# Winograd block products for the QKV projection, with a new step pipeline, a DRAM spill of the residual, and resized SBUF and PSUM pools

A Trainium2 kernel in Tile, reviewed for correctness before it was run.

## The reference

~~~python
import numpy as np
import jax
import jax.numpy as jnp
def _softmax(x, axis=-1):
    return jax.nn.softmax(x, axis=axis)
def _gelu(x):
    return jax.nn.gelu(x, approximate=True)
def _silu(x):
    return jax.nn.silu(x)
def _sigmoid(x):
    return jax.nn.sigmoid(x)
def _layernorm(x, axis=-1, eps=1e-5):
    m = jnp.mean(x, axis=axis, keepdims=True)
    v = jnp.var(x, axis=axis, keepdims=True)
    return (x - m) / jnp.sqrt(v + eps)
def _scatter_add(tgt, idx, src, axis=0):
    return tgt.at[idx].add(src)
def _segment_sum(src, seg, n):
    return jax.ops.segment_sum(src, seg, n)
kernel_name = 'mk_adj_preln_d2_adj_512_4bbcff'
def setup_inputs(seed: int = 0):
    np.random.seed(seed)
    _w = jnp.asarray
    def _rec_inputs():
        import jax
        import jax.numpy as jnp
        _gk = jax.random.key(seed)
        x = -0.0003929 + 0.9999 * jax.random.normal(jax.random.fold_in(_gk, 1), (128, 128, 512), jnp.float32)
        _w = (1.0 + jnp.arange(128, dtype=jnp.float32)) ** -0.5
        _w = _w / _w.mean()
        _pij = jnp.clip(0.0625 * _w[:, None] * _w[None, :], 0.0, 1.0)
        _a = jax.random.uniform(jax.random.fold_in(_gk, 2), (128, 128)) < _pij
        _a = jnp.logical_or(_a, jnp.eye(128, dtype=bool))
        _af = _a.astype(jnp.float32)
        _af = _af * jax.random.uniform(jax.random.fold_in(_gk, 3), (128, 128), jnp.float32, 0.05, 1)
        adj = _af
        return x, adj
    x, adj = _rec_inputs()
    def _L0_gnn_setup():
        import jax, jax.numpy as jnp
        import numpy as np
        B, N, D, O = (8, 4096, 512, 512)
        key = jax.random.key(seed)
        k1, k2, k3, k4 = jax.random.split(key, 4)
        x = jax.random.normal(k1, (B, N, D), dtype=jnp.float32)
        adj = jax.random.uniform(k2, (N, N), dtype=jnp.float32)
        weight = jax.random.normal(k3, (D, O), dtype=jnp.float32) * 0.02
        bias = jax.random.normal(k4, (O,), dtype=jnp.float32) * 0.02
        return {'x': x, 'adj': adj, 'weight': weight, 'bias': bias}
    _L0_gnn_all = _L0_gnn_setup()
    _L0_gnn_in = {k: v for k, v in _L0_gnn_all.items() if k in ('weight', 'bias', )}
    del _L0_gnn_all
    def _L1_gnn_setup():
        import jax, jax.numpy as jnp
        import numpy as np
        B, N, D, H = (16, 1025, 512, 8)
        LN_EPS = 1e-05
        def _make_mask(key, n):
            n_proto = n - 1
            adj = jax.random.bernoulli(key, 0.03, (n_proto, n_proto)).astype(jnp.float32)
            adj = jnp.clip(adj + adj.T + jnp.eye(n_proto, dtype=jnp.float32), 0.0, 1.0)
            mask = jnp.zeros((n, n), dtype=jnp.float32)
            mask = mask.at[0, :].set(1.0).at[:, 0].set(1.0)
            mask = mask.at[1:, 1:].set(adj)
            return mask
        key = jax.random.key(seed)
        ks = jax.random.split(key, 7)
        s = 1.0 / np.sqrt(D)
        return {'x': jax.random.normal(ks[0], (B, N, D), dtype=jnp.float32), 'w_qkv': jax.random.uniform(ks[1], (D, 3 * D), dtype=jnp.float32, minval=-s, maxval=s), 'w_proj': jax.random.uniform(ks[2], (D, D), dtype=jnp.float32, minval=-s, maxval=s), 'b_proj': jnp.zeros((D,), dtype=jnp.float32), 'ln_gamma': jnp.ones((D,), dtype=jnp.float32), 'ln_beta': jnp.zeros((D,), dtype=jnp.float32), 'attn_mask': _make_mask(ks[3], N)}
    _L1_gnn_all = _L1_gnn_setup()
    _L1_gnn_in = {k: v for k, v in _L1_gnn_all.items() if k in ('w_qkv', 'w_proj', 'b_proj', 'ln_gamma', 'ln_beta', )}
    del _L1_gnn_all
    return {
        "x": x,
        "adj": adj,
        "L0_gnn_weight": _L0_gnn_in["weight"],
        "L0_gnn_bias": _L0_gnn_in["bias"],
        "L1_gnn_w_qkv": _L1_gnn_in["w_qkv"],
        "L1_gnn_w_proj": _L1_gnn_in["w_proj"],
        "L1_gnn_b_proj": _L1_gnn_in["b_proj"],
        "L1_gnn_ln_gamma": _L1_gnn_in["ln_gamma"],
        "L1_gnn_ln_beta": _L1_gnn_in["ln_beta"],
    }
def reference(x, adj, L0_gnn_weight, L0_gnn_bias, L1_gnn_w_qkv, L1_gnn_w_proj, L1_gnn_b_proj, L1_gnn_ln_gamma, L1_gnn_ln_beta):
    import jax
    import jax.numpy as jnp
    def _L0_gnn_ref(x, adj, weight, bias):
        import jax, jax.numpy as jnp
        import numpy as np
        B, N, D, O = (8, 4096, 512, 512)
        y = jnp.einsum('nm,bmd->bnd', adj, x)
        out = jnp.einsum('bnd,do->bno', y, weight) + bias
        return out
    def _L1_gnn_ref(x, w_qkv, w_proj, b_proj, ln_gamma, ln_beta, attn_mask):
        import jax, jax.numpy as jnp
        import numpy as np
        B, N, D, H = (16, 1025, 512, 8)
        LN_EPS = 1e-05
        def _make_mask(key, n):
            n_proto = n - 1
            adj = jax.random.bernoulli(key, 0.03, (n_proto, n_proto)).astype(jnp.float32)
            adj = jnp.clip(adj + adj.T + jnp.eye(n_proto, dtype=jnp.float32), 0.0, 1.0)
            mask = jnp.zeros((n, n), dtype=jnp.float32)
            mask = mask.at[0, :].set(1.0).at[:, 0].set(1.0)
            mask = mask.at[1:, 1:].set(adj)
            return mask
        b, n, d = x.shape
        hd = d // H
        scale = hd ** (-0.5)
        qkv = (x @ w_qkv).reshape(b, n, 3, H, hd).transpose(2, 0, 3, 1, 4)
        q, k, v = (qkv[0], qkv[1], qkv[2])
        attn = jnp.einsum('bhnd,bhmd->bhnm', q, k) * scale
        attn = jnp.where(attn_mask[None, None] == 0, -jnp.inf, attn)
        attn = jax.nn.softmax(attn, axis=-1)
        o = jnp.einsum('bhnm,bhmd->bhnd', attn, v).transpose(0, 2, 1, 3).reshape(b, n, d)
        o = o @ w_proj + b_proj
        mu = jnp.mean(o, axis=-1, keepdims=True)
        var = jnp.mean(jnp.square(o - mu), axis=-1, keepdims=True)
        ln = (o - mu) * jax.lax.rsqrt(var + LN_EPS) * ln_gamma + ln_beta
        return o + ln
    h = jnp.maximum(_layernorm(x, axis=-1), 0.0)
    x = x + _L0_gnn_ref(h, adj, L0_gnn_weight, L0_gnn_bias)
    h = jnp.maximum(_layernorm(x, axis=-1), 0.0)
    x = x + _L1_gnn_ref(h, L1_gnn_w_qkv, L1_gnn_w_proj, L1_gnn_b_proj, L1_gnn_ln_gamma, L1_gnn_ln_beta, adj)
    return x
~~~

## The kernel before

This version passed the check below.

~~~python
from contextlib import ExitStack
import concourse.bass as bass
import concourse.tile as tile
from concourse import mybir
from concourse.masks import make_identity
from concourse._compat import with_exitstack
F32 = mybir.dt.float32
AF = mybir.ActivationFunctionType
ALU = mybir.AluOpType
AX = mybir.AxisListType
P = 128
EPS = 1e-5
MASKED = 1e30
@with_exitstack
def kernel_body(
    ctx: ExitStack,
    tc: tile.TileContext,
    x: bass.AP,
    adj: bass.AP,
    w0: bass.AP,
    b0: bass.AP,
    w_qkv: bass.AP,
    w_proj: bass.AP,
    b_proj: bass.AP,
    gamma: bass.AP,
    beta: bass.AP,
    out: bass.AP,
):
    nc = tc.nc
    B, N, D = x.shape
    H = 8
    HD = D // H
    C = D // P
    G = 4
    Q, R = 4, 32
    assert N == P and HD * 2 == P and B % G == 0
    scale = HD ** -0.5
    const = ctx.enter_context(tc.tile_pool(name="const", bufs=1))
    work = ctx.enter_context(tc.tile_pool(name="work", bufs=2))
    stat = ctx.enter_context(tc.tile_pool(name="stat", bufs=4))
    dram = ctx.enter_context(tc.tile_pool(name="dram", bufs=3, space=bass.MemoryType.DRAM))
    psum = ctx.enter_context(tc.tile_pool(name="psum", bufs=4, space=bass.MemoryType.PSUM))
    ctx.enter_context(tc.manual_schedule())
    X, H0, YT, X1, H1, H1T, QKT, V, S, PT, OT, O, ST0, ST1, STO = ({} for _ in range(15))
    def mm_psum(name):
        return psum.tile([P, 512], F32, tag="mm", name=name)
    def load(i):
        X[i] = work.tile([P, D], F32, name="x", bufs=5)
        nc.sync.dma_start(out=X[i], in_=x[i])
    LOAD = 14
    for i in range(2):
        load(i)
    ident = const.tile([P, P], F32)
    make_identity(nc, ident)
    minus_half = const.tile([P, 1], F32)
    nc.vector.memset(minus_half, -0.5)
    adj_sb = const.tile([P, P], F32)
    nc.sync.dma_start(out=adj_sb, in_=adj)
    b0_b = const.tile([P, D], F32)
    nc.sync.dma_start(out=b0_b, in_=b0.partition_broadcast(P))
    w0_sb = const.tile([P, C, D], F32)
    nc.sync.dma_start(out=w0_sb, in_=w0.rearrange("(c p) o -> p c o", p=P))
    wqkv_sb = const.tile([P, C, 3 * D], F32)
    wp_sb = const.tile([P, C, D], F32)
    bp_b = const.tile([P, D], F32)
    gamma_b = const.tile([P, D], F32)
    beta_b = const.tile([P, D], F32)
    def load_layer1():
        nc.sync.dma_start(out=wqkv_sb, in_=w_qkv.rearrange("(c p) o -> p c o", p=P))
        nc.sync.dma_start(out=wp_sb, in_=w_proj.rearrange("(c p) o -> p c o", p=P))
        for t, src in ((bp_b, b_proj), (gamma_b, gamma), (beta_b, beta)):
            nc.sync.dma_start(out=t, in_=src.partition_broadcast(P))
    adjT = const.tile([P, P], F32)
    pa = mm_psum("pa")
    nc.tensor.transpose(pa[:, :P], adj_sb, ident)
    nc.scalar.copy(adjT, pa[:, :P])
    maskb = const.tile([P, P], F32)
    edge = const.tile([P, P], F32)
    some = const.tile([P, 1], F32)
    nc.vector.tensor_scalar(edge, adj_sb, 0.0, None, op0=ALU.not_equal)
    nc.vector.tensor_reduce(some, edge, AX.X, ALU.max)
    nc.vector.reciprocal(some, some)
    nc.vector.tensor_scalar(some, some, 0.0, None, op0=ALU.mult)
    nc.vector.tensor_scalar(edge, edge, 1.0, MASKED, op0=ALU.subtract, op1=ALU.mult)
    nc.vector.tensor_scalar(maskb, edge, some, None, op0=ALU.add)
    def stats_of(src):
        st = stat.tile([P, nc.vector.BN_STATS_DIM], F32, name="st")
        nc.vector.bn_stats(st, src)
        mv = stat.tile([P, nc.vector.BN_AGGR_DIM], F32, name="mv")
        nc.vector.bn_aggr(mv, st)
        ve = stat.tile([P, 1], F32, name="ve")
        nc.vector.tensor_scalar(ve, mv[:, 1:2], EPS, None, op0=ALU.add)
        rs = stat.tile([P, 1], F32, name="rs")
        nc.gpsimd.tensor_tensor(rs, ve, minus_half, op=ALU.pow)
        return mv[:, 0:1], rs
    def exchange(dst, src):
        w = src.shape[2]
        d = dram.tile([P, Q, w], F32, name=f"d{w}")
        nc.sync.dma_start(out=d, in_=src)
        for q in range(Q):
            nc.sync.dma_start(out=dst[q * R:(q + 1) * R, :, :],
                              in_=d[:, q, :].rearrange("(n r) w -> r n w", n=Q))
    def relu_norm(dst, src, mean, rs):
        shift = stat.tile([P, 1], F32, name="shift")
        nc.vector.tensor_scalar(shift, mean, rs, -1.0, op0=ALU.mult, op1=ALU.mult)
        nc.scalar.activation(dst, src, AF.Relu, bias=shift, scale=rs)
    def norm0(i):
        H0[i] = work.tile([P, D], F32, name="h0", bufs=3)
        ST0[i] = stats_of(X[i])
    def norm0_out(i):
        relu_norm(H0[i], X[i], *ST0.pop(i))
        nc.gpsimd.tensor_tensor(X[i], X[i], b0_b, op=ALU.add)
    def mix(i):
        p = mm_psum("pmix")
        for c in range(C):
            nc.tensor.matmul(p[:, c * P:(c + 1) * P], lhsT=H0[i][:, c * P:(c + 1) * P], rhs=adjT,
                             start=True, stop=True)
        YT[i] = work.tile([P, C, P], F32, name="yT")
        nc.scalar.copy(YT[i].rearrange("p c n -> p (c n)"), p)
        del H0[i]
    def layer0(i):
        p = mm_psum("pl0")
        for c in range(C):
            nc.tensor.matmul(p, lhsT=YT[i][:, c, :], rhs=w0_sb[:, c, :], start=(c == 0), stop=(c == C - 1))
        X1[i] = work.tile([P, D], F32, name="x1", bufs=11)
        nc.vector.tensor_tensor(X1[i], p, X[i], op=ALU.add)
        ST1[i] = stats_of(X1[i])
        del X[i], YT[i]
    def norm1_out(i):
        h1 = work.tile([P, Q, C, R], F32, name="h1")
        relu_norm(h1.rearrange("p q c r -> p c q r"), X1[i].rearrange("p (c q r) -> p c q r", c=C, q=Q),
                  *ST1.pop(i))
        H1[i] = work.tile([P, Q, C * R], F32, name="h1x")
        exchange(H1[i], h1.rearrange("p q c r -> p q (c r)"))
        nc.gpsimd.tensor_tensor(X1[i], X1[i], beta_b, op=ALU.add)
    def flip(i):
        g, j = divmod(i, G)
        if j == 0:
            H1T[g] = work.tile([P, C, G, P], F32, name="h1T")
        nc.vector.transpose(H1T[g][:, :, j, :].rearrange("p c (q r) -> p q c r", q=Q),
                            H1.pop(i).rearrange("p q (c r) -> p q c r", c=C))
    def qk(i, k):
        g, m = i // G, 2 * (i % G) + k
        if m == 0:
            QKT[g] = work.tile([P, 2 * C, G, P], F32, name="qkT")
        p = mm_psum("pqk")
        for c in range(C):
            nc.tensor.matmul(p, lhsT=wqkv_sb[:, c, m * P:(m + 1) * P],
                             rhs=H1T[g][:, c, :, :].rearrange("p b n -> p (b n)"),
                             start=(c == 0), stop=(c == C - 1))
        nc.scalar.copy(QKT[g][:, m, :, :].rearrange("p b n -> p (b n)"), p)
    def values(i):
        g, j = divmod(i, G)
        p = mm_psum("pv")
        for c in range(C):
            nc.tensor.matmul(p, lhsT=H1T[g][:, c, j, :], rhs=wqkv_sb[:, c, 2 * D:], start=(c == 0),
                             stop=(c == C - 1))
        V[i] = work.tile([P, D], F32, name="v", bufs=7)
        nc.scalar.copy(V[i], p)
    def scores(i):
        g, j = divmod(i, G)
        ps = [psum.tile([P, C, P], F32, tag="at", name=f"ps{e}") for e in range(2)]
        for c in range(C):
            for e in range(2):
                r = slice(e * HD, (e + 1) * HD)
                nc.tensor.matmul(ps[e][:, c, :], lhsT=QKT[g][r, c, j, :], rhs=QKT[g][r, C + c, j, :],
                                 start=True, stop=True)
        s = S[i] = work.tile([P, 2 * C, P], F32, name="s", bufs=1)
        m4 = maskb.unsqueeze(1).to_broadcast([P, C, P])
        for e in range(2):
            nc.vector.tensor_tensor(s[:, e * C:(e + 1) * C, :], ps[e], m4, op=ALU.add)
    def softmax_shift(i):
        s = S[i]
        mx = stat.tile([P, H], F32, name="mx")
        nc.vector.tensor_reduce(mx, s, AX.X, ALU.max)
        nc.vector.tensor_tensor(s, s, mx.unsqueeze(2).to_broadcast([P, H, P]), op=ALU.subtract)
    def softmax_exp(i):
        nc.scalar.activation(S[i], S[i], AF.Exp, scale=scale)
    def softmax_divide(i):
        s = S[i]
        sm = stat.tile([P, H], F32, name="sm")
        nc.vector.tensor_reduce(sm, s, AX.X, ALU.add)
        nc.vector.reciprocal(sm, sm)
        sq = work.tile([P, Q, H, R], F32, name="sq", bufs=1)
        nc.gpsimd.tensor_tensor(sq, s.rearrange("p h (q r) -> p q h r", q=Q),
                                sm.unsqueeze(1).unsqueeze(3).to_broadcast([P, Q, H, R]), op=ALU.mult)
        S[i] = work.tile([P, Q, H * R], F32, name="sx")
        exchange(S[i], sq.rearrange("p q h r -> p q (h r)"))
    def flip_probs(i):
        PT[i] = work.tile([P, 2 * C, P], F32, name="pT")
        nc.vector.transpose(PT[i].rearrange("p h (q r) -> p q h r", q=Q),
                            S.pop(i).rearrange("p q (h r) -> p q h r", h=H))
    def attend(i):
        p = psum.tile([P, C, P], F32, tag="at", name="po")
        for c in range(C):
            for e in range(2):
                h = (2 * c + e) * HD
                nc.tensor.matmul(p[e * HD:(e + 1) * HD, c, :], lhsT=V[i][:, h:h + HD],
                                 rhs=PT[i][:, e * C + c, :], start=True, stop=True)
        OT[i] = work.tile([P, C, P], F32, name="oT")
        nc.scalar.copy(OT[i], p)
        del V[i], PT[i]
    def project(i):
        p = mm_psum("pp")
        for c in range(C):
            nc.tensor.matmul(p, lhsT=OT[i][:, c, :], rhs=wp_sb[:, c, :], start=(c == 0), stop=(c == C - 1))
        o = O[i] = work.tile([P, D], F32, name="o")
        nc.vector.tensor_tensor(o, p, bp_b, op=ALU.add)
        STO[i] = stats_of(o)
        del OT[i]
    def finish(i):
        o = O.pop(i)
        mean, rs = STO.pop(i)
        t = work.tile([P, D], F32, name="t", bufs=2)
        nc.vector.scalar_tensor_tensor(t, o, mean, gamma_b, op0=ALU.subtract, op1=ALU.mult)
        nc.gpsimd.tensor_tensor(o, o, X1[i], op=ALU.add)
        nc.vector.scalar_tensor_tensor(t, t, rs, o, op0=ALU.mult, op1=ALU.add)
        nc.sync.dma_start(out=out[i], in_=t)
        del X1[i]
    def at(f, i, *a):
        if 0 <= i < B:
            f(i, *a)
    for i in range(2 - LOAD, B + 1):
        at(norm1_out, i + 8)
        if i > 2 - LOAD:
            at(load, i + LOAD - 1)
        if i == 4 - LOAD:
            load_layer1()
        at(scores, i)
        at(softmax_shift, i)
        at(qk, i + G, 0)
        at(flip_probs, i - 1)
        at(softmax_exp, i)
        at(norm0, i + 11)
        at(mix, i + 10)
        at(softmax_divide, i)
        at(norm0_out, i + 11)
        at(qk, i + G, 1)
        at(attend, i - 1)
        at(values, i + 4)
        at(flip, i + 8)
        at(project, i - 1)
        at(finish, i - 1)
        at(layer0, i + 9)
_INS = ["x", "adj", "L0_gnn_weight", "L0_gnn_bias", "L1_gnn_w_qkv", "L1_gnn_w_proj", "L1_gnn_b_proj",
        "L1_gnn_ln_gamma", "L1_gnn_ln_beta"]
_OUTS = [((128, 128, 512), "float32")]
def kernel(**inputs):
    import numpy as _np
    import concourse.bacc as _bacc
    import concourse.tile as _tile
    from concourse import mybir as _mybir
    from concourse.bass_utils import run_bass_kernel_spmd as _run
    nc = _bacc.Bacc("TRN2", target_bir_lowering=False, num_devices=1)
    arrays, args = {}, []
    for name in _INS:
        a = _np.ascontiguousarray(inputs[name])
        arrays[f"in_{name}_dram"] = a
        args.append(nc.dram_tensor(f"in_{name}_dram", a.shape, _mybir.dt.from_np(a.dtype), kind="ExternalInput").ap())
    for i, (shape, dtype) in enumerate(_OUTS):
        dt = _mybir.dt.from_np(_np.dtype(dtype))
        args.append(nc.dram_tensor(f"out_{i}_dram", shape, dt, kind="ExternalOutput").ap())
    with _tile.TileContext(nc) as tc:
        kernel_body(tc, *args)
    r = _run(nc, [arrays], core_ids=[0])
    got = tuple(r.results[0][f"out_{i}_dram"] for i in range(len(_OUTS)))
    return got[0]
~~~

## The change

The QKV projection of each group of four images becomes one level of Winograd's 2×2 block algorithm: seven block products instead of eight, with partial sums kept in PSUM between products. Left sums are built on GpSimd from the transposed activations, and weight sums are built once on VectorE. A generator with 21 steps per group spreads the products across four iterations of the main loop. To make room in SBUF, the layer-1 residual is spilled to DRAM and reloaded just before the last stage, and several buffer counts are lowered.

~~~diff
--- before.py
+++ after.py
@@ -38,17 +38,17 @@
     const = ctx.enter_context(tc.tile_pool(name="const", bufs=1))
     work = ctx.enter_context(tc.tile_pool(name="work", bufs=2))
     stat = ctx.enter_context(tc.tile_pool(name="stat", bufs=4))
     dram = ctx.enter_context(tc.tile_pool(name="dram", bufs=3, space=bass.MemoryType.DRAM))
-    psum = ctx.enter_context(tc.tile_pool(name="psum", bufs=4, space=bass.MemoryType.PSUM))
+    psum = ctx.enter_context(tc.tile_pool(name="psum", bufs=2, space=bass.MemoryType.PSUM))
     ctx.enter_context(tc.manual_schedule())
-    X, H0, YT, X1, H1, H1T, QKT, V, S, PT, OT, O, ST0, ST1, STO = ({} for _ in range(15))
+    X, H0, YT, X1, X1D, H1, H1T, LEFT, QKT, V, S, PT, OT, O, ST0, ST1, STO = ({} for _ in range(17))
     def mm_psum(name):
         return psum.tile([P, 512], F32, tag="mm", name=name)
     def load(i):
         X[i] = work.tile([P, D], F32, name="x", bufs=5)
         nc.sync.dma_start(out=X[i], in_=x[i])
-    LOAD = 14
+    LOAD = 12
     for i in range(2):
         load(i)
     ident = const.tile([P, P], F32)
     make_identity(nc, ident)
@@ -59,18 +59,29 @@
     b0_b = const.tile([P, D], F32)
     nc.sync.dma_start(out=b0_b, in_=b0.partition_broadcast(P))
     w0_sb = const.tile([P, C, D], F32)
     nc.sync.dma_start(out=w0_sb, in_=w0.rearrange("(c p) o -> p c o", p=P))
-    wqkv_sb = const.tile([P, C, 3 * D], F32)
+    wqk_sb = const.tile([P, 7, 2, D], F32)
+    wv_sb = const.tile([P, 7, 2, D // 2], F32)
     wp_sb = const.tile([P, C, D], F32)
     bp_b = const.tile([P, D], F32)
     gamma_b = const.tile([P, D], F32)
     beta_b = const.tile([P, D], F32)
     def load_layer1():
-        nc.sync.dma_start(out=wqkv_sb, in_=w_qkv.rearrange("(c p) o -> p c o", p=P))
+        for w, lo in ((wqk_sb, 0), (wv_sb, 2 * D)):
+            n = w.shape[3]
+            for k, row, col in ((0, 0, 0), (4, 0, 1), (5, 1, 0), (3, 1, 1)):
+                nc.sync.dma_start(out=w[:, k], in_=w_qkv[row * 2 * P:(row + 1) * 2 * P, lo + col * n:lo + (col + 1) * n]
+                                  .rearrange("(c p) o -> p c o", p=P))
         nc.sync.dma_start(out=wp_sb, in_=w_proj.rearrange("(c p) o -> p c o", p=P))
         for t, src in ((bp_b, b_proj), (gamma_b, gamma), (beta_b, beta)):
             nc.sync.dma_start(out=t, in_=src.partition_broadcast(P))
+    def combine_weights():
+        for w in (wqk_sb, wv_sb):
+            nc.vector.tensor_tensor(w[:, 1], w[:, 4], w[:, 0], op=ALU.subtract)
+            nc.vector.tensor_tensor(w[:, 2], w[:, 3], w[:, 1], op=ALU.subtract)
+            nc.vector.tensor_tensor(w[:, 4], w[:, 3], w[:, 4], op=ALU.subtract)
+            nc.vector.tensor_tensor(w[:, 6], w[:, 5], w[:, 2], op=ALU.subtract)
     adjT = const.tile([P, P], F32)
     pa = mm_psum("pa")
     nc.tensor.transpose(pa[:, :P], adj_sb, ident)
     nc.scalar.copy(adjT, pa[:, :P])
@@ -104,9 +115,9 @@
         shift = stat.tile([P, 1], F32, name="shift")
         nc.vector.tensor_scalar(shift, mean, rs, -1.0, op0=ALU.mult, op1=ALU.mult)
         nc.scalar.activation(dst, src, AF.Relu, bias=shift, scale=rs)
     def norm0(i):
-        H0[i] = work.tile([P, D], F32, name="h0", bufs=3)
+        H0[i] = work.tile([P, D], F32, name="h0", bufs=2)
         ST0[i] = stats_of(X[i])
     def norm0_out(i):
         relu_norm(H0[i], X[i], *ST0.pop(i))
         nc.gpsimd.tensor_tensor(X[i], X[i], b0_b, op=ALU.add)
@@ -121,9 +132,9 @@
     def layer0(i):
         p = mm_psum("pl0")
         for c in range(C):
             nc.tensor.matmul(p, lhsT=YT[i][:, c, :], rhs=w0_sb[:, c, :], start=(c == 0), stop=(c == C - 1))
-        X1[i] = work.tile([P, D], F32, name="x1", bufs=11)
+        X1[i] = work.tile([P, D], F32, name="x1", bufs=3)
         nc.vector.tensor_tensor(X1[i], p, X[i], op=ALU.add)
         ST1[i] = stats_of(X1[i])
         del X[i], YT[i]
     def norm1_out(i):
@@ -132,39 +143,89 @@
                   *ST1.pop(i))
         H1[i] = work.tile([P, Q, C * R], F32, name="h1x")
         exchange(H1[i], h1.rearrange("p q c r -> p q (c r)"))
         nc.gpsimd.tensor_tensor(X1[i], X1[i], beta_b, op=ALU.add)
+        X1D[i] = dram.tile([P, D], F32, name="x1d", bufs=14)
+        nc.sync.dma_start(out=X1D[i], in_=X1.pop(i))
+    def reload(i):
+        X1[i] = work.tile([P, D], F32, name="x1b", bufs=2)
+        nc.sync.dma_start(out=X1[i], in_=X1D.pop(i))
     def flip(i):
         g, j = divmod(i, G)
         if j == 0:
             H1T[g] = work.tile([P, C, G, P], F32, name="h1T")
         nc.vector.transpose(H1T[g][:, :, j, :].rearrange("p c (q r) -> p q c r", q=Q),
                             H1.pop(i).rearrange("p q (c r) -> p q c r", c=C))
-    def qk(i, k):
-        g, m = i // G, 2 * (i % G) + k
-        if m == 0:
-            QKT[g] = work.tile([P, 2 * C, G, P], F32, name="qkT")
-        p = mm_psum("pqk")
-        for c in range(C):
-            nc.tensor.matmul(p, lhsT=wqkv_sb[:, c, m * P:(m + 1) * P],
-                             rhs=H1T[g][:, c, :, :].rearrange("p b n -> p (b n)"),
-                             start=(c == 0), stop=(c == C - 1))
-        nc.scalar.copy(QKT[g][:, m, :, :].rearrange("p b n -> p (b n)"), p)
-    def values(i):
-        g, j = divmod(i, G)
-        p = mm_psum("pv")
-        for c in range(C):
-            nc.tensor.matmul(p, lhsT=H1T[g][:, c, j, :], rhs=wqkv_sb[:, c, 2 * D:], start=(c == 0),
-                             stop=(c == C - 1))
-        V[i] = work.tile([P, D], F32, name="v", bufs=7)
-        nc.scalar.copy(V[i], p)
+    def left_factors(g):
+        h = H1T[g]
+        a11, a12, a21, a22 = (h[:, c:c + 2, b:b + 2, :] for b in (0, 2) for c in (0, 2))
+        s1, s2, s3, s4 = (work.tile([P, 2, 2, P], F32, name=f"sum{k}", bufs=1) for k in range(4))
+        nc.gpsimd.tensor_tensor(s1, a21, a22, op=ALU.add)
+        nc.gpsimd.tensor_tensor(s2, s1, a11, op=ALU.subtract)
+        nc.gpsimd.tensor_tensor(s4, a12, s2, op=ALU.subtract)
+        nc.gpsimd.tensor_tensor(s3, a11, a21, op=ALU.subtract)
+        LEFT[g] = (a11, s1, s2, s4, s3, a12, a22)
+    def product(g, kind, k, p):
+        left = LEFT[g][k]
+        for half in range(2):
+            for c in range(2):
+                if kind == "v":
+                    lhsT, rhs = left[:, c, half, :], wv_sb[:, k, c, :]
+                else:
+                    m = 2 * kind + half
+                    lhsT, rhs = wqk_sb[:, k, c, m * P:(m + 1) * P], left[:, c].rearrange("p b n -> p (b n)")
+                first = k in (0, 1, 5)
+                nc.tensor.matmul(p[:, half, :], lhsT=lhsT, rhs=rhs, start=first and half == 0 and c == 0,
+                                 stop=k in (3, 5, 6) and c == 1, skip_group_check=True)
+    def chain(g):
+        if g == 0:
+            combine_weights()
+        qa, qb = (work.tile([P, 2 * C, 2, P], F32, name="qkT", bufs=3) for _ in range(2))
+        QKT[g] = (qa, qb)
+        for kind in (0, 1, "v"):
+            if kind == "v":
+                va, vb = (work.tile([P, 2, D], F32, name="v", bufs=3) for _ in range(2))
+                V[g] = (va, vb)
+                outs = [t[:, :, n * 2 * P:(n + 1) * 2 * P] for t in (va, vb) for n in range(2)]
+            else:
+                outs = [t[:, n * C + 2 * kind:n * C + 2 * kind + 2].rearrange("p m b n -> p m (b n)")
+                        for t in (qa, qb) for n in range(2)]
+            c11, c12, c21, c22 = outs
+            X_ = psum.tile([P, 2, 2 * P], F32, tag="cx", name="cx")
+            product(g, kind, 0, X_)
+            r1 = work.tile([P, 2, 2 * P], F32, name="r1", bufs=1)
+            nc.scalar.copy(r1, X_)
+            yield
+            Y_ = psum.tile([P, 2, 2 * P], F32, tag="cy", name="cy", bufs=1)
+            product(g, kind, 1, Y_)
+            r5 = work.tile([P, 2, 2 * P], F32, name="r5", bufs=1)
+            nc.scalar.copy(r5, Y_)
+            yield
+            product(g, kind, 2, X_)
+            r2 = work.tile([P, 2, 2 * P], F32, name="r2", bufs=1)
+            nc.scalar.copy(r2, X_)
+            yield
+            product(g, kind, 3, Y_)
+            nc.vector.tensor_tensor(c12, Y_, r2, op=ALU.add)
+            yield
+            product(g, kind, 4, X_)
+            nc.vector.tensor_tensor(c22, X_, r5, op=ALU.add)
+            yield
+            Z_ = psum.tile([P, 2, 2 * P], F32, tag="cz", name="cz", bufs=1)
+            product(g, kind, 5, Z_)
+            nc.vector.tensor_tensor(c11, Z_, r1, op=ALU.add)
+            yield
+            product(g, kind, 6, X_)
+            nc.scalar.copy(c21, X_)
+            yield
     def scores(i):
         g, j = divmod(i, G)
+        qk = QKT[g][j // 2]
         ps = [psum.tile([P, C, P], F32, tag="at", name=f"ps{e}") for e in range(2)]
         for c in range(C):
             for e in range(2):
                 r = slice(e * HD, (e + 1) * HD)
-                nc.tensor.matmul(ps[e][:, c, :], lhsT=QKT[g][r, c, j, :], rhs=QKT[g][r, C + c, j, :],
+                nc.tensor.matmul(ps[e][:, c, :], lhsT=qk[r, c, j % 2, :], rhs=qk[r, C + c, j % 2, :],
                                  start=True, stop=True)
         s = S[i] = work.tile([P, 2 * C, P], F32, name="s", bufs=1)
         m4 = maskb.unsqueeze(1).to_broadcast([P, C, P])
         for e in range(2):
@@ -183,24 +244,25 @@
         nc.vector.reciprocal(sm, sm)
         sq = work.tile([P, Q, H, R], F32, name="sq", bufs=1)
         nc.gpsimd.tensor_tensor(sq, s.rearrange("p h (q r) -> p q h r", q=Q),
                                 sm.unsqueeze(1).unsqueeze(3).to_broadcast([P, Q, H, R]), op=ALU.mult)
-        S[i] = work.tile([P, Q, H * R], F32, name="sx")
+        S[i] = work.tile([P, Q, H * R], F32, name="sx", bufs=1)
         exchange(S[i], sq.rearrange("p q h r -> p q (h r)"))
     def flip_probs(i):
         PT[i] = work.tile([P, 2 * C, P], F32, name="pT")
         nc.vector.transpose(PT[i].rearrange("p h (q r) -> p q h r", q=Q),
                             S.pop(i).rearrange("p q (h r) -> p q h r", h=H))
     def attend(i):
-        p = psum.tile([P, C, P], F32, tag="at", name="po")
+        v = V[i // G][i % G // 2][:, i % 2, :]
+        p = mm_psum("po").rearrange("p (c n) -> p c n", c=C)
         for c in range(C):
             for e in range(2):
                 h = (2 * c + e) * HD
-                nc.tensor.matmul(p[e * HD:(e + 1) * HD, c, :], lhsT=V[i][:, h:h + HD],
+                nc.tensor.matmul(p[e * HD:(e + 1) * HD, c, :], lhsT=v[:, h:h + HD],
                                  rhs=PT[i][:, e * C + c, :], start=True, stop=True)
         OT[i] = work.tile([P, C, P], F32, name="oT")
         nc.scalar.copy(OT[i], p)
-        del V[i], PT[i]
+        del PT[i]
     def project(i):
         p = mm_psum("pp")
         for c in range(C):
             nc.tensor.matmul(p, lhsT=OT[i][:, c, :], rhs=wp_sb[:, c, :], start=(c == 0), stop=(c == C - 1))
@@ -219,30 +281,44 @@
         del X1[i]
     def at(f, i, *a):
         if 0 <= i < B:
             f(i, *a)
-    for i in range(2 - LOAD, B + 1):
-        at(norm1_out, i + 8)
-        if i > 2 - LOAD:
-            at(load, i + LOAD - 1)
-        if i == 4 - LOAD:
+    chains = {}
+    def steps(i):
+        g, j = divmod(i - 1, G)
+        return chains[g + 1] if g + 1 in chains else iter(())
+    for i in range(-LOAD, B + 1):
+        g, j = divmod(i - 1, G)
+        if j == 0 and 0 <= g + 1 < B // G:
+            chains[g + 1] = chain(g + 1)
+        step = steps(i)
+        at(load, i + LOAD)
+        if i == 2 - LOAD:
             load_layer1()
         at(scores, i)
+        at(reload, i - 1)
+        next(step, None)
         at(softmax_shift, i)
-        at(qk, i + G, 0)
+        at(flip, i + 7)
+        at(layer0, i + 8)
+        at(softmax_exp, i)
+        next(step, None)
         at(flip_probs, i - 1)
-        at(softmax_exp, i)
-        at(norm0, i + 11)
-        at(mix, i + 10)
         at(softmax_divide, i)
-        at(norm0_out, i + 11)
-        at(qk, i + G, 1)
+        at(norm1_out, i + 8)
+        at(norm0, i + 10)
+        at(mix, i + 9)
+        next(step, None)
+        at(norm0_out, i + 10)
         at(attend, i - 1)
-        at(values, i + 4)
-        at(flip, i + 8)
+        next(step, None)
+        if j == G - 1 and 0 <= g + 2 < B // G:
+            left_factors(g + 2)
         at(project, i - 1)
         at(finish, i - 1)
-        at(layer0, i + 9)
+        next(step, None)
+        if j == G - 1:
+            next(step, None)
 _INS = ["x", "adj", "L0_gnn_weight", "L0_gnn_bias", "L1_gnn_w_qkv", "L1_gnn_w_proj", "L1_gnn_b_proj",
         "L1_gnn_ln_gamma", "L1_gnn_ln_beta"]
 _OUTS = [((128, 128, 512), "float32")]
 def kernel(**inputs):
~~~

## The check

The check is the build for the chip, then a run in the instruction-level simulator with its race detector on. The run must end, and the outputs must be finite and agree with the reference within bounds. The ways it can end:

A. it passes
B. a data race: two accesses to the same memory (SBUF, PSUM or DRAM) that nothing orders, a PSUM bank conflict among them
C. a semaphore race: a wait that different increments can meet, or an increment or clear that is not ordered with a wait and can change what the wait sees
D. deadlock or hang: instructions wait on each other for ever, whether the build finds the cycle, the simulator stops, or the run times out
E. NaN or inf turns up in an output or on the way
F. wrong values: finite, but they differ from the reference by more than the check allows
G. a read of memory that was never written or still holds another tile's data, or an access out of bounds
H. the build refuses the kernel: no space, an operand or instruction that the hardware rules do not allow, or a check of the builder such as low-precision accumulation
I. the chip stops the program with an error

## The review, before the run

**Algebra.** The slots of `w` are B11=0, B12=4, B21=5, B22=3. `combine_weights` gives w1=B12−B11=T1, w2=B22−T1=T2, w4=B22−B12=T3 and w6=B21−T2=−T4. B12 is read into w1 before w4 is overwritten.
- `LEFT` is (a11, s1, s2, s4, s3, a12, a22), which matches those slots.
- X runs P1, then U2, then U3, then U3−P4=c21. Y is P5, then P5+P3, and with r2=U2 it gives c12. X at U3 plus r5 gives c22. Z+r1 gives c11. All four blocks are right.

**Layouts.** `n * C + 2 * kind` places Q blocks at 0..3 and K blocks at 4..7. `qa` holds images 0 and 1, `qb` images 2 and 3, as `QKT[g][j // 2]` expects. For V, `half` is the image and `n` the 256-column half, which agrees with `V[i // G][i % G // 2][:, i % 2, :]`. Every block is written before it is read.

**PSUM written-bits (least trust).** `start=first and half == 0 and c == 0` sets the flag once per bank. Each of X_, Y_ and Z_ is exactly 2 KiB with M=128, so that matmul clears the bits of the whole bank in all quadrants.
- Half 1, c 0 then overwrites, and later products accumulate. The Trainium skill's "PSUM — Partial Sum Buffer" lists this as a working idiom for groups sharing a bank.
- The copies to r1, r5 and r2 read open groups. The same page allows a synchronised mid-group read, and Tile orders each copy against the matmuls on both sides. `skip_group_check=True` covers the unusual start and stop pattern.

**Banks.** mm 2 + at 2 + cx 2 + cy 1 + cz 1 = 8, exactly full.

**Step count.** Five `next` calls in each of four iterations, plus one at j==3, make 21. The chain yields 3×7=21 times. Chain k covers i=4k−3..4k, and Q and K end at step 14 (i=4k−1), before `scores(4k)`. V ends at i=4k, before `attend(4k)` at i=4k+1.

**Slots reused in flight.**
- sum0..3, bufs=1: `left_factors(k)` runs after step 19 of the previous chain. Steps 20 and 21 use only a12 and a22.
- qkT, bufs=3: `qb(g)` takes the slot of `qa(g-1)`, last read by `scores(4g-3)` at the top of the iteration that starts chain g.
- v, bufs=3: `vb(g)` is first written at i=4g, and `va(g-1)` is last read at i=4g−2.
- h1T, bufs=2: `flip(4k)` at i=4k−7 follows the end of chain k−2 at i=4k−8.
- sx, bufs=1: `flip_probs(i-1)` precedes `softmax_divide(i)`.
- h0, bufs=2: `mix(i+8)` ran in the previous trip.
- x, bufs=5: `load(i+12)` needs X[i+7], finished in the previous trip.
- x1d: about ten tiles are live. x1b, bufs=2, is used and finished in one trip.
- r1, r5, r2, Y_ and Z_ are each dead before the next kind.

Every slot wait therefore points backward in program order, so in-order engines have no cycle.

**Duplicate load.** Images 0 and 1 are loaded before the loop and again at i=−12 and −11. The first two tiles are never read, which costs only traffic.

**DRAM spill.** The store follows the in-place GpSimd add, and the reload nine trips later is ordered by Tile, as in `exchange`.

**SBUF.** const ≈70,208 B, work 137,216 B and stat 896 B total 208,320 B per partition. The Trainium skill's "SBUF — State Buffer" gives about 208 KiB (212,992 B) usable. It fits with about 4.6 KB spare.

**Operands.** Each VectorE combine reads one PSUM tensor and one SBUF tensor. GpSimd touches only SBUF. Matmul N is 256.

**Numerics.** One fp32 Winograd level adds a few rounding errors, and no step amplifies them.

A 0.84, B 0.02, C 0.01, D 0.03, E 0.01, F 0.03, G 0.02, H 0.03, I 0.01

Forecast: A

## The result

The version passed the check. It also gave the right result on a Trainium2 chip.

## Which parts matter

Each of these was run through the same check:

- the change without its part at lines 108 to 125 (from `H0[i] = work.tile([P, D], F32, name="h0", bufs=3)`) of the kernel before: was refused by the build ("ValueError: Not enough space for pool "work" with 152 kb per partition, max_allocated=0 in MemoryType.SB. There was 139.28125 kb per partition left /   Pool allocated at kernel.py:39 /   line 340, in kernel: kernel_body(tc, *args)")

## Why

**PSUM accumulation.** Three banks carry partial sums: X_ takes products 0, 2, 4 and 6, Y_ takes 1 and 3, and Z_ takes 5.
- `first = k in (0, 1, 5)` with `start=first and half == 0 and c == 0` gives each bank exactly one start per kind. That start clears the written-bits of the whole bank. Half 1 then overwrites at c 0, and everything later adds.
- Had the test been `first and c == 0`, the start of half 1 would have cleared the bits of half 0. Product 2 would then have overwritten P1 in half 0 instead of adding to it, giving finite wrong values. Not run.
- The mid-group copies, such as `nc.scalar.copy(r1, X_)`, touch the same tile as the matmuls before and after them, so Tile orders all three.

**Block algebra.** With U2 = P1 + P6 and U3 = U2 + P7, the results are c11 = P2 + r1, c12 = (P5 + P3) + r2, c22 = U3 + r5 and c21 = U3 − P4.
- The sign of P4 comes from `w[:, 6], w[:, 5], w[:, 2]` with `ALU.subtract`, which stores B21 − T2.
- `w[:, 1]` reads slot 4 before that slot is rewritten in place. Moving the line that writes slot 4 to the front would build T1 from T3. Not run.

**Step count.** The chain yields 7 × 3 = 21 times. The loop calls `next` five times per trip for four trips, plus once at `j == G - 1`, which is 21. One call fewer would leave the last c21 of V unwritten when `attend` reads it. Not run.

**A tight slot: qkT, `bufs=3`.** Tiles alternate qa, qb, so qb(g) takes the slot of qa(g−1).
- The last reader of qa(g−1) is `scores(4g-3)`, at the top of trip 4g−3. The first write of qb(g) is c22 at step 5, the end of the same trip. The holder precedes the waiter in code.
- With `bufs=2`, qb(g) would take qb(g−1), whose last reader `scores(4g-1)` comes two trips after the write. The VectorE write of c22 would come first in code and wait for that later reader. VectorE's later score additions, and product 6 on TensorE, would queue behind it, which is a deadlock if engines keep code order. Not run.

**Sums, `bufs=1`.** `left_factors` follows step 19, the last use of a sum (s3 in product 4). Of the entries of `LEFT`, steps 20 and 21 read only a12 and a22.

**Space.** The one run with a part left out restores `bufs=3` for h0 and `bufs=11` for x1. Tiles of both tags take 2 KiB per partition, so this adds 2 + 16 = 18 KiB.
- The build refused it: work needed 152 kb and 139.28125 kb was left. So work is 134 kb in the version that passed, and about 5.28 kb remains before the 896 B of stat.
- By this arithmetic x1 alone (150 kb) would still be refused and h0 alone (136 kb) would fit. Neither was run separately.
- Three x1 slots suffice because the store of `X1.pop(i)` ends each tile's use in the trip that wrote it. The residual waits nine trips in `x1d`. In code order at most nine of those tiles are live at a store. Shrinking x1 without the spill would make layer0 wait for a `finish` several trips later in code. Not run.

**PSUM space.** mm 2, at 2, cx 2, cy 1 and cz 1 fill all eight banks. With the pool default left at 4 the same tags would ask for 14. Not run.

**Not settled.** Only the lowered h0 and x1 counts were tested by removal, both together. What another start pattern, slot count or step count would do rests on reading. The error margin and the speed are not shown.

## On a chip

The chip result is shown and right for this version, so the shared-bank accumulation and the mid-group reads worked there as well as in the simulator. The Trainium skill's "PSUM — Partial Sum Buffer" supports both: later groups may overwrite where one start has cleared the bank, and a synchronised read of a partial sum is allowed. How many chip runs were made, and whether the version is faster, is not shown.

## The review in hindsight

The forecast of A was right. The deciding steps were the written-bits trace ("sets the flag once per bank"), the bank sum of exactly 8, and the slot count that paired first writes with earlier last reads. It also worked out the qkT pairing correctly.

Its figure for work is confirmed by the refused build. The review gave work as 137,216 B, which is 134 KiB, exactly the refused 152 kb less the 18 KiB that the restored counts add.

One small difference remains. The review left about 4.6 KB spare, taking 212,992 B as usable. The build's 139.28125 kb is 142,624 B. Adding the review's 70,208 B for const gives 212,832 B, which is 160 B lower, so the spare is nearer 4.4 KB. Nothing shown says where the 160 B go, and the conclusion does not depend on it.

"about ten tiles are live" is slightly loose: counting the reload that comes earlier in the same trip, nine are live when a new one is stored. It does not matter here.

## What to carry to other kernels

When a change adds weight copies and scratch tiles, sum every tag's bytes times its `bufs` against what the build has left; here restoring two older counts was enough to be refused. When several partial sums are open at once in disjoint columns of one PSUM bank, follow the bank's matmuls in issue order and check that the first one carries `start`, that its output covers every 32-partition quadrant the others write, and that no later one sets `start` while a sum is open. When a generator spreads work over loop trips, count its yields against the `next` calls, and place each slot's last reader and next first write in code order.
